# A change to a kernel

A Trainium2 kernel in Tile for eight cores. Each change is traced through the code before it is run; then its result is given, and at the end why.

## The inputs

From the reference program:

~~~python
kernel_name = 'mk_xattn_ffn_d1_seqx_r2_b9cb98'
~~~

The reference program's inputs, by name, type and shape, before any split over the cores:

~~~text
x: bfloat16 [16, 512, 512]
ctx_1024: bfloat16 [16, 120, 512]
L0_xattn_Wq: bfloat16 [512, 512]
L0_xattn_Wk: bfloat16 [512, 512]
L0_xattn_Wv: bfloat16 [512, 512]
L0_xattn_Wo: bfloat16 [512, 512]
L0_ffn_w_gate: bfloat16 [1536, 512]
L0_ffn_w_up: bfloat16 [1536, 512]
L0_ffn_w_down: bfloat16 [512, 1536]
~~~

## The kernel

This version passes the check below.

~~~python
import numpy as np
from concourse import mybir, bass
from concourse.libnrt import PhysicalAddress, logical_to_physical_core_id, get_dma_mask_from_physical
A = mybir.AluOpType
AF = mybir.ActivationFunctionType
AX = mybir.AxisListType
ET = mybir.EngineType
BF = mybir.dt.bfloat16
F32 = mybir.dt.float32
I16 = mybir.dt.int16
U16 = mybir.dt.uint16
G8 = [list(range(8))]
MESH = ("core_a", "core_b", "hbm")
QMAX = 32767.0
MAGIC = 12582912.0
SHIFT = 2.0 ** -33
def input_shard_spec():
    return {
        "x": (MESH, None, None),
        "ctx_1024": (MESH, None, None),
        "L0_ffn_w_gate": (MESH, None),
        "L0_ffn_w_up": (MESH, None),
        "L0_ffn_w_down": (MESH, None),
    }
def _consts():
    ident = np.eye(128, dtype=np.float32)
    J = np.zeros((128, 128), np.float32)
    for i in range(64):
        J[2 * i, 2 * i + 1] = -1.0
        J[2 * i + 1, 2 * i] = 1.0
    sel = np.zeros((128, 2, 32), np.float32)
    bsel = np.zeros((128, 2, 128), np.float32)
    for g in range(2):
        sel[:120, g, g] = SHIFT
        sel[:120, g, 2:] = SHIFT
        for r in range(4):
            bsel[32 * r + g, g, 32 * r:32 * r + 32] = 1.0
    inv = 10000.0 ** (-np.arange(0, 32, 2, dtype=np.float64) / 32)
    ang = np.arange(512)[None, :] * inv[(np.arange(128) % 32) // 2][:, None]
    parts = [ident, J.T, J, sel.reshape(128, -1), bsel.reshape(128, -1), np.cos(ang), np.sin(ang)]
    return np.concatenate(parts, 1).astype(mybir.dt.np(BF))
def kernel(tc, ins, outs):
    nc = tc.nc
    V, S, P, T = nc.vector, nc.scalar, nc.gpsimd, nc.tensor
    out = outs[0][:, :, :].flatten_outer_dims()
    with tc.sbuf_pool(name="mem", bufs=1) as mem, tc.sbuf_pool(name="small", bufs=1) as sm:
        _body(tc, nc, V, S, P, T, ins, out, mem, sm)
def _body(tc, nc, V, S, P, T, ins, out, mem, sm):
    uid = [0]
    def st(cols, dt=F32):
        uid[0] += 1
        return sm.tile([128, cols], dt, name="sc%d" % uid[0])
    def at(kb, shape, dt, name, bufs=1):
        return mem.tile(shape, dt, name=name, offset=int(kb * 1024), bufs=bufs)
    CW = 128 * 3 + 64 + 256 + 1024
    cst = at(0, [128, CW], BF, "cst")
    ident, JT, J = cst[:, 0:128], cst[:, 128:256], cst[:, 256:384]
    sel = cst[:, 384:448].rearrange("p (g c) -> p g c", g=2)
    bsel = cst[:, 448:704].rearrange("p (g c) -> p g c", g=2)
    cosT, sinT = cst[:, 704:1216], cst[:, 1216:1728]
    identf = sm.tile([128, 128], F32, name="identf")
    onesf = sm.tile([128, 128], F32, name="onesf")
    eps = sm.tile([128, 1], F32, name="eps")
    V.memset(eps[:], 1e-5)
    V.memset(onesf[:], 1.0)
    x1 = at(4, [128, 8, 512], BF, "x1")
    WgT = at(12, [128, 4, 1536], BF, "WgT")
    WuT = at(24, [128, 4, 1536], BF, "WuT")
    WdT = at(36, [128, 8, 12, 64], BF, "WdT")
    hT = at(48, [128, 4, 1024], BF, "hT")
    hmax = at(154, [128, 2, 512], BF, "hmax")
    def exchange(vals, nv, ppool, ptag):
        uid[0] += 1
        e = sm.tile([128, 8, nv], F32, name="ex%d" % uid[0])
        with tc.collective(replica_groups=G8, shared_outs=[e[:]], sems=1) as cc:
            (r,) = cc.sems
            inc = cc.remote_dma_broadcast_einops(e[:], vals[:], remote_sem=r, repeat="R p f -> S p R f")
            cc.wait_inc(r, inc, acquire=[e[:]])
        m = st(nv)
        V.tensor_reduce(out=m[:], in_=e[:].rearrange("p r f -> p f r"), axis=AX.X, op=A.max)
        d = sm.tile([128, nv, 128], F32, name="exd%d" % uid[0])
        for j in range(nv):
            V.tensor_scalar(out=d[:, j, :], in0=identf[:], scalar1=m[:, j:j + 1], scalar2=None, op0=A.mult)
        pt = ppool.tile([128, 2, 512], F32, name="pex", tag=ptag)
        for j in range(nv):
            T.matmul(pt[:, 0, 128 * j:128 * j + 128], lhsT=onesf[:], rhs=d[:, j, :], start=True, stop=True)
        res = st(nv)
        V.tensor_reduce(out=res[:], in_=pt[:, 0, 0:128 * nv].rearrange("p (f n) -> p f n", f=nv), axis=AX.X, op=A.max)
        return res
    def ts(out_, in_, s1, op0, s2=None, op1=None):
        if op1 is None:
            V.tensor_scalar(out=out_, in0=in_, scalar1=s1, scalar2=None, op0=op0)
        else:
            V.tensor_scalar(out=out_, in0=in_, scalar1=s1, scalar2=s2, op0=op0, op1=op1)
    with tc.psum_pool(name="psa", bufs=3) as psa, tc.psum_pool(name="pso", bufs=1) as pso, \
            tc.manual_schedule(engines={ET.PE, ET.Activation, ET.DVE, ET.Pool, ET.SP}):
        S.preload_act_table_set("natural_log_exp_and_others")
        tab = nc.inline_tensor(_consts(), name="cst_table")
        xt = at(56, [128, 8, 512], BF, "xt")
        xl = ins["x"][:, :, :].flatten_outer_dims().rearrange("(t p) d -> p t d", p=128)
        cx = at(96, [128, 2, 512], BF, "cx")
        Wt = {n: at(kb, [128, 4, 512], BF, n) for n, kb in (("Wq", 80), ("Wk", 84), ("Wv", 88), ("Wo", 92))}
        wg = at(168, [128, 2, 512], BF, "wg")
        wu = at(170, [128, 2, 512], BF, "wu")
        wd = at(172, [128, 768], BF, "wd")
        def load_x(i):
            nc.sync.dma_start(out=xt[:, 2 * i:2 * i + 2, :], in_=xl[:, 2 * i:2 * i + 2, :])
        def load_w(n):
            nc.sync.dma_start(out=Wt[n][:], in_=ins["L0_xattn_" + n][:, :].rearrange("(k p) e -> p k e", p=128))
        load_x(0)
        nc.sync.dma_start(out=cst[:, 0:128], in_=tab[:, 0:128])
        load_x(1)
        nc.sync.dma_start(out=cx[0:120], in_=ins["ctx_1024"][:, :, :].rearrange("b s d -> s b d"))
        load_w("Wk")
        load_w("Wq")
        nc.sync.dma_start(out=cst[:, 128:CW], in_=tab[:, 128:CW])
        load_x(2)
        load_x(3)
        load_w("Wv")
        nc.sync.dma_start(out=wg[0:96], in_=ins["L0_ffn_w_gate"][:, :].rearrange("(a p) d -> p a d", p=96))
        nc.sync.dma_start(out=wu[0:96], in_=ins["L0_ffn_w_up"][:, :].rearrange("(a p) d -> p a d", p=96))
        for i in range(2):
            nc.sync.dma_start(out=wd[64 * i:64 * i + 64, :], in_=ins["L0_ffn_w_down"][:, 768 * i:768 * i + 768])
        load_w("Wo")
        def psA():
            return psa.tile([128, 2, 512], F32, name="pA", tag="a")
        warm_in = at(148, [128, 512], BF, "warm_in")
        V.memset(warm_in[:], 0.0)
        def warm(p_, n):
            for _ in range(n):
                T.matmul(p_, lhsT=warm_in[:, 0:128], rhs=warm_in[:, 0:p_.shape[1]], start=True, stop=True)
        def stats(srcs):
            uid[0] += 1
            bs = sm.tile([128, 2, 6], F32, name="bs%d" % uid[0])
            mv = sm.tile([128, 2, 2], F32, name="mv%d" % uid[0])
            for j in range(2):
                V.bn_stats(out=bs[:, j, :], in_=srcs[j])
            for j in range(2):
                V.bn_aggr(out=mv[:, j, :], in_=bs[:, j, :])
            nm, ln, rs = st(2), st(2), st(2)
            ts(nm[:], mv[:, :, 0], -1.0, A.mult)
            S.activation(out=ln[:], in_=mv[:, :, 1], func=AF.Ln, bias=eps[:, 0:1])
            S.activation(out=rs[:], in_=ln[:], func=AF.Exp, scale=-0.5)
            return nm, rs
        def apply(src, dst, i, co):
            for j in range(2):
                ts(dst[:, 2 * i + j, :], src[:, 2 * i + j, :], co[0][:, j:j + 1], A.add, co[1][:, j:j + 1], A.mult)
        def transpose_pair(src, i, dst, eng):
            pt = psa.tile([128, 2, 4, 128], BF, name="ptr", tag="a")
            for j in range(2):
                for k in range(4):
                    T.transpose(pt[:, j, k, :], src[:, 2 * i + j, 128 * k:128 * k + 128], ident)
            o_ = dst[:, :, 256 * i:256 * i + 256].rearrange("p k (j c) -> p j k c", j=2)
            if eng is S:
                S.activation(out=o_, in_=pt[:], func=AF.Copy)
            else:
                V.tensor_copy(out=o_, in_=pt[:])
        def xtile(i):
            return [xt[:, 2 * i + j, :] for j in range(2)]
        xn = at(64, [128, 8, 512], BF, "xn")
        xnT = at(72, [128, 4, 1024], BF, "xnT")
        cT = at(98, [128, 4, 2, 120], BF, "cT")
        kraw = at(54, [128, 4, 2, 120], BF, "kraw")
        k1 = at(100, [128, 4, 2, 120], BF, "k1")
        k2 = at(102, [128, 4, 2, 120], BF, "k2")
        krj = at(104, [128, 2, 4, 2, 120], BF, "krj")
        Vt = at(108, [128, 2, 512], BF, "Vt")
        t1 = [[at(110 + 4 * b + 2 * m, [128, 2, 512], BF, "t1_%d%d" % (b, m)) for m in range(2)] for b in range(2)]
        t2 = [[at(118 + 4 * b + 2 * m, [128, 2, 512], BF, "t2_%d%d" % (b, m)) for m in range(2)] for b in range(2)]
        def k_pair(mp):
            pk = psA()
            for j in range(2):
                for k in range(4):
                    T.matmul(pk[:, j, 0:240], lhsT=Wt["Wk"][:, k, 128 * (2 * mp + j):128 * (2 * mp + j) + 128], rhs=cT[:, k, :, :], start=k == 0, stop=k == 3)
            S.activation(out=kraw[:, 2 * mp:2 * mp + 2, :, :], in_=pk[:, :, 0:240].rearrange("p j (b c) -> p j b c", b=2), func=AF.Copy)
        def k_rope(mp):
            for tb, dst in ((cosT, k1), (sinT, k2)):
                V.tensor_tensor(out=dst[:, 2 * mp:2 * mp + 2, :, :].rearrange("p m b c -> p (m b) c"), in0=kraw[:, 2 * mp:2 * mp + 2, :, :].rearrange("p m b c -> p (m b) c"), in1=tb[:, None, 0:120].broadcast_to([128, 4, 120]), op=A.mult)
        def k_merge(m):
            pk = psA()
            T.matmul(pk[:, 0, 0:240], lhsT=ident, rhs=k1[:, m, :, :], start=True, stop=False)
            T.matmul(pk[:, 0, 0:240], lhsT=JT, rhs=k2[:, m, :, :], start=False, stop=True)
            T.matmul(pk[:, 1, 0:240], lhsT=J, rhs=k1[:, m, :, :], start=True, stop=False)
            T.matmul(pk[:, 1, 0:240], lhsT=ident, rhs=k2[:, m, :, :], start=False, stop=True)
            S.activation(out=krj[:, :, m, :, :].rearrange("p a b c -> p a (b c)"), in_=pk[:, :, 0:240], func=AF.Copy)
        def q_pair(b, mp, pq=None):
            qb = at(126 + 4 * b + 2 * mp, [128, 2, 512], BF, "qb_%d%d" % (b, mp))
            pq = pq or psA()
            for j in range(2):
                m = 2 * mp + j
                for k in range(4):
                    T.matmul(pq[:, j, :], lhsT=Wt["Wq"][:, k, 128 * m:128 * m + 128], rhs=xnT[:, k, 512 * b:512 * b + 512], start=k == 0, stop=k == 3)
            S.activation(out=qb[:], in_=pq[:], func=AF.Copy)
            return qb
        def q_rope(b, mp, qb):
            V.tensor_tensor(out=t1[b][mp][:], in0=qb[:], in1=cosT[:, None, :].broadcast_to([128, 2, 512]), op=A.mult)
            V.tensor_tensor(out=t2[b][mp][:], in0=qb[:], in1=sinT[:, None, :].broadcast_to([128, 2, 512]), op=A.mult)
        wv_, qs_ = {}, {}
        def quant_scale(w, np_, nblk, n):
            wv = w[0:np_].rearrange("p a d -> p (a d)") if len(w.shape) == 3 else w[0:np_]
            wv_[n] = wv.rearrange("p (n c) -> p n c", c=32)
            am = sm.tile([128, nblk], F32, name=n + "am")
            V.tensor_reduce(out=am[0:np_], in_=wv_[n], axis=AX.X, op=A.max, apply_absolute_value=True)
            ts(am[0:np_], am[0:np_], 1.0 / 7.0, A.mult, 1e-12, A.max)
            ri = sm.tile([128, nblk], F32, name=n + "ri")
            V.reciprocal(out=ri[0:np_], in_=am[0:np_])
            qs_[n] = am, ri
        def quant_rows(np_, nblk, n):
            am, ri = qs_[n]
            q = at({"g": 48, "u": 50, "d": 52}[n], [128, nblk, 32], I16, "wq" + n)
            P.tensor_tensor(out=q[0:np_], in0=wv_[n], in1=ri[0:np_, :, None].broadcast_to([np_, nblk, 32]), op=A.mult)
            r = at({"g": 174, "u": 176, "d": 178}[n], [128, nblk, 32], BF, "wr" + n)
            P.tensor_tensor(out=r[0:np_], in0=q[0:np_], in1=am[0:np_, :, None].broadcast_to([np_, nblk, 32]), op=A.mult)
            return r
        def gather(dst, src, pat):
            with tc.collective(replica_groups=G8, shared_outs=[dst], sems=1) as cc:
                (r,) = cc.sems
                inc = cc.remote_dma_broadcast_einops(dst, src, remote_sem=r, repeat=pat)
                cc.wait_inc(r, inc, acquire=[dst])
        def gather_gu(r, dst, n):
            r = r[:].rearrange("p n c -> p (n c)").rearrange("p (a d) -> p a d", a=2)
            pt = psa.tile([128, 4, 256], BF, name="pwt", tag="a")
            for a in range(2):
                for k in range(4):
                    T.transpose(pt[:, k, 96 * a:96 * a + 96], r[0:96, a, 128 * k:128 * k + 128], ident[0:96, 0:96])
            wT = at({"g": 181.5, "u": 183}[n], [128, 4, 192], BF, "wT" + n)
            V.tensor_copy(out=wT[:], in_=pt[:, :, 0:192])
            gather(dst[:], wT[:], "R p k c -> S p k (R c)")
        def gather_d(r):
            r = r[:].rearrange("p n c -> p (n c)")
            pt = psa.tile([128, 6, 2, 64], BF, name="pwt", tag="a")
            for i in range(6):
                T.transpose(pt[:, i, :, :], r[:, 128 * i:128 * i + 128], ident)
            wT = at(180, [128, 12, 64], BF, "wTd")
            V.tensor_copy(out=wT[:].rearrange("p (h i) c -> p i h c", h=2), in_=pt[:])
            gather(WdT[:], wT[:], "R p i c -> S p R i c")
        attnT = at(72, [128, 4, 1024], BF, "attnT")
        scs, es, Obs, Dps = {}, {}, {}, {}
        def scores(b, g):
            sc = [psA() for _ in range(2)]
            for kk, tt, first in ((0, t1, True), (1, t2, False)):
                for r in range(4):
                    T.matmul(sc[r // 2][0:120, r % 2, :], lhsT=krj[32 * r:32 * r + 32, kk, g, b, :], rhs=tt[b][g // 2][32 * r:32 * r + 32, g % 2, :], start=first, stop=not first, tile_position=(32 * r, 0))
            scs[b, g] = sc
        def expo(b, g):
            es[b, g] = []
            for j in range(2):
                e = at(156, [128, 2, 512], BF, "e", 6)
                S.activation(out=e[0:120], in_=scs[b, g][j][0:120], func=AF.Exp, scale=32.0 ** -0.5)
                es[b, g].append(e)
        def pv_(b, g, eng):
            if g % 2 == 0:
                Dps[b, g // 2] = pso.tile([128, 512], F32, name="Dp")
            Dp = Dps[b, g // 2]
            Op = pso.tile([128, 512], F32, name="Op")
            for r in range(4):
                h = 4 * g + r
                T.matmul(Op[32 * r:32 * r + 32, :], lhsT=Vt[0:120, b, 32 * h:32 * h + 32], rhs=es[b, g][r // 2][0:120, r % 2, :], start=True, stop=True, tile_position=(0, 32 * r))
            for r in range(4):
                T.matmul(Dp[32 * r:32 * r + 32, :], lhsT=sel[0:120, g % 2, :], rhs=es[b, g][r // 2][0:120, r % 2, :], start=g % 2 == 0, stop=g % 2 == 1, tile_position=(0, 32 * r))
            Obs[b, g] = at(134 + 4 * b + g, [128, 512], BF, "Ob%d_%d" % (b, g))
            if eng is S:
                S.activation(out=Obs[b, g][:], in_=Op[:], func=AF.Copy)
            else:
                V.tensor_copy(out=Obs[b, g][:], in_=Op[:])
        def recip(b, gp):
            l = at(142, [128, 512], F32, "rD", 2)
            S.activation(out=l[:], in_=Dps[b, gp][:], func=AF.Ln)
            rb = at(146, [128, 512], BF, "rDb", 2)
            S.activation(out=rb[:], in_=l[:], func=AF.Exp, scale=-1.0)
            return rb
        def normalise(b, gp, rb):
            pr = psA()
            for j in range(2):
                T.matmul(pr[:, j, :], lhsT=bsel[:, j, :], rhs=rb[:], start=True, stop=True)
            for j in range(2):
                V.tensor_tensor(out=attnT[:, 2 * gp + j, 512 * b:512 * b + 512], in0=pr[:, j, :], in1=Obs[b, 2 * gp + j][:], op=A.mult)
        h_ = at(64, [128, 8, 512], BF, "h_")
        def project(po, i, ks):
            for j in range(2):
                for k in ks:
                    T.matmul(po[:, j, :], lhsT=attnT[:, k, 128 * (2 * i + j):128 * (2 * i + j) + 128], rhs=Wt["Wo"][:, k, :], start=k == 0, stop=False)
                if ks[-1] == 3:
                    T.matmul(po[:, j, :], lhsT=ident, rhs=xt[:, 2 * i + j, :], start=False, stop=True)
        def residual(po, i):
            S.activation(out=x1[:, 2 * i:2 * i + 2, :], in_=po[:], func=AF.Copy)
            return stats([po[:, j, :] for j in range(2)])
        def absmax(i):
            if i == 0:
                ts(hmax[:].bitcast(U16), h_[:, 0:2, :].bitcast(U16), 0x7fff, A.bitwise_and)
                return
            ab = at(150, [128, 2, 512], BF, "ab", 2)
            ts(ab[:].bitcast(U16), h_[:, 2 * i:2 * i + 2, :].bitcast(U16), 0x7fff, A.bitwise_and)
            V.tensor_tensor(out=hmax[:], in0=hmax[:], in1=ab[:], op=A.max)
        pw = psA()
        warm(pw[:, 0, :], 7)
        co = {0: stats(xtile(0))}
        pt = psa.tile([128, 4, 256], BF, name="pct", tag="a")
        for b in range(2):
            for k in range(4):
                T.transpose(pt[:, k, 128 * b:128 * b + 120], cx[0:120, b, 128 * k:128 * k + 128], ident[0:120, 0:120])
        V.tensor_copy(out=identf[:], in_=ident)
        co[1] = stats(xtile(1))
        apply(xt, xn, 0, co[0])
        V.tensor_copy(out=cT[:], in_=pt[:].rearrange("p k (b c) -> p k b c", b=2)[:, :, :, 0:120])
        transpose_pair(xn, 0, xnT, S)
        apply(xt, xn, 1, co[1])
        k_pair(0)
        transpose_pair(xn, 1, xnT, V)
        k_pair(1)
        qb0 = q_pair(0, 0)
        k_rope(0)
        k_rope(1)
        q_rope(0, 0, qb0)
        for m in range(4):
            k_merge(m)
            if m == 1:
                co[2] = stats(xtile(2))
        scores(0, 0)
        pv = psA()
        for b in range(2):
            for k in range(4):
                T.matmul(pv[0:120, b, :], lhsT=cT[:, k, b, :], rhs=Wt["Wv"][:, k, :], start=k == 0, stop=k == 3)
        expo(0, 0)
        S.activation(out=Vt[0:120], in_=pv[0:120], func=AF.Copy, scale=SHIFT)
        qb1 = q_pair(0, 1)
        apply(xt, xn, 2, co[2])
        co[3] = stats(xtile(3))
        q_rope(0, 1, qb1)
        apply(xt, xn, 3, co[3])
        scores(0, 1)
        expo(0, 1)
        transpose_pair(xn, 2, xnT, V)
        transpose_pair(xn, 3, xnT, V)
        pv_(0, 0, V)
        quant_scale(wg, 96, 32, "g")
        quant_scale(wu, 96, 32, "u")
        quant_scale(wd, 128, 24, "d")
        rg = quant_rows(96, 32, "g")
        ru = quant_rows(96, 32, "u")
        rd = quant_rows(128, 24, "d")
        scores(0, 2)
        expo(0, 2)
        qb0 = q_pair(1, 0)
        pv_(0, 1, V)
        q_rope(1, 0, qb0)
        scores(0, 3)
        rb = recip(0, 0)
        expo(0, 3)
        qb1 = q_pair(1, 1)
        pv_(0, 2, V)
        q_rope(1, 1, qb1)
        normalise(0, 0, rb)
        scores(1, 0)
        expo(1, 0)
        gather_gu(rg, WgT, "g")
        pv_(0, 3, V)
        scores(1, 1)
        rb = recip(0, 1)
        expo(1, 1)
        gather_gu(ru, WuT, "u")
        pv_(1, 0, V)
        normalise(0, 1, rb)
        scores(1, 2)
        po = psA()
        project(po, 0, [0, 1, 2, 3])
        expo(1, 2)
        co[0] = residual(po, 0)
        pv_(1, 1, V)
        scores(1, 3)
        rb = recip(1, 0)
        expo(1, 3)
        apply(x1, h_, 0, co[0])
        po = psA()
        project(po, 1, [0, 1, 2, 3])
        pv_(1, 2, V)
        co[1] = residual(po, 1)
        normalise(1, 0, rb)
        apply(x1, h_, 1, co[1])
        absmax(0)
        pv_(1, 3, V)
        rb = recip(1, 1)
        transpose_pair(h_, 0, hT, S)
        po2 = psA()
        project(po2, 2, [0, 1])
        normalise(1, 1, rb)
        project(po2, 2, [2, 3])
        co[2] = residual(po2, 2)
        po3 = psA()
        project(po3, 3, [0, 1, 2, 3])
        transpose_pair(h_, 1, hT, S)
        absmax(1)
        co[3] = residual(po3, 3)
        apply(x1, h_, 2, co[2])
        transpose_pair(h_, 2, hT, S)
        apply(x1, h_, 3, co[3])
        absmax(2)
        transpose_pair(h_, 3, hT, S)
        absmax(3)
        V.tensor_tensor(out=hmax[:, 0, :], in0=hmax[:, 0, :], in1=hmax[:, 1, :], op=A.max)
        hm = st(1)
        V.tensor_reduce(out=hm[:], in_=hmax[:, 0, :], axis=AX.X, op=A.max)
        gather_d(rd)
    with tc.psum_pool(name="psf", bufs=4) as psf:
        M = exchange(hm, 1, psf, "f")
        sh, ish = st(1), st(1)
        ts(sh[:], M[:], 1.0 / QMAX, A.mult, 1e-12, A.max)
        V.reciprocal(out=ish[:], in_=sh[:])
        hq = [at(104 + 4 * i, [128, 4, 512], BF, "hq%d" % i) for i in range(2)]
        for i in range(2):
            for k in range(0, 4, 2):
                src = hT[:, k:k + 2, 512 * i:512 * i + 512]
                ts(src.bitcast(I16), src, ish[:, 0:1], A.mult)
                V.tensor_copy(out=hq[i][:, k:k + 2, :], in_=src.bitcast(I16))
        def proj(WT, it):
            p_ = psf.tile([128, 2, 512], F32, name="pf_", tag="f")
            for half in range(2):
                for k in range(4):
                    T.matmul(p_[:, half, :], lhsT=WT[:, k, 128 * it:128 * it + 128], rhs=hq[half][:, k, :], start=k == 0, stop=k == 3)
            return p_
        def fold(acc, src, op, first):
            if first:
                V.tensor_copy(out=acc[:], in_=src)
            else:
                V.tensor_tensor(out=acc[:], in0=acc[:], in1=src, op=op)
        Gt = [at(56 + 2 * i, [128, 1024], BF, "G%d" % i) for i in range(12)]
        gmx, gmn, smn = [at(112 + 2 * i, [128, 1024], BF, n) for i, n in enumerate(("gmx", "gmn", "smn"))]
        for it in range(12):
            p_ = proj(WgT, it)
            pv_ = p_[:].rearrange("p a c -> p (a c)")
            S.activation(out=Gt[it][:], in_=pv_, func=AF.Copy)
            si = at(122, [128, 1024], BF, "sit", 3)
            S.activation(out=si[:], in_=pv_, func=AF.Silu, scale=sh[:, 0:1])
            fold(gmx, Gt[it][:], A.max, it == 0)
            fold(gmn, Gt[it][:], A.min, it == 0)
            fold(smn, si[:], A.min, it == 0)
        gv = st(3)
        V.tensor_reduce(out=gv[:, 0:1], in_=gmx[:], axis=AX.X, op=A.max)
        V.tensor_reduce(out=gv[:, 1:2], in_=gmn[:], axis=AX.X, op=A.min, negate=True)
        V.tensor_reduce(out=gv[:, 2:3], in_=smn[:], axis=AX.X, op=A.min, negate=True)
        GM = exchange(gv, 3, psf, "f")
        mg, sg, isg, c1 = st(1), st(1), st(1), st(1)
        V.tensor_tensor(out=mg[:], in0=GM[:, 0:1], in1=GM[:, 1:2], op=A.max)
        V.tensor_tensor(out=mg[:], in0=mg[:], in1=sh[:], op=A.mult)
        ts(sg[:], mg[:], 1.0 / QMAX, A.mult, 1e-12, A.max)
        V.reciprocal(out=isg[:], in_=sg[:])
        V.tensor_tensor(out=c1[:], in0=isg[:], in1=sh[:], op=A.mult)
        mb, mi, ms, mu, mp = st(1, BF), st(1, I16), st(1, BF), st(1, U16), st(1, BF)
        V.tensor_copy(out=mb[:], in_=GM[:, 0:1])
        ts(mi[:], mb[:], c1[:, 0:1], A.mult)
        S.activation(out=ms[:], in_=mi[:], func=AF.Sigmoid, scale=sg[:, 0:1])
        ts(mu[:], ms[:], 65536.0, A.mult)
        V.tensor_tensor(out=mp[:], in0=mi[:], in1=mu[:], op=A.mult)
        m2, t65, s2, is2, c2 = st(1), st(1), st(1), st(1), st(1)
        ts(t65[:], sg[:], 1.0 / 65536.0, A.mult)
        V.scalar_tensor_tensor(out=m2[:], in0=mp[:], scalar=t65[:, 0:1], in1=GM[:, 2:3], op0=A.mult, op1=A.max)
        ts(s2[:], m2[:], 1.0 / QMAX, A.mult, 1e-12, A.max)
        V.reciprocal(out=is2[:], in_=s2[:])
        V.tensor_tensor(out=c2[:], in0=is2[:], in1=t65[:], op=A.mult)
        Ut = [at(80 + 2 * i, [128, 1024], BF, "U%d" % i) for i in range(12)]
        umx = at(118, [128, 1024], BF, "umx")
        for it in range(12):
            p_ = proj(WuT, it)
            S.activation(out=Ut[it][:], in_=p_[:].rearrange("p a c -> p (a c)"), func=AF.Copy)
            ab = at(128, [128, 1024], BF, "abt", 3)
            ts(ab[:].bitcast(U16), Ut[it][:].bitcast(U16), 0x7fff, A.bitwise_and)
            fold(umx, ab[:], A.max, it == 0)
        for it in range(12):
            gi = Gt[it][:].bitcast(I16)
            P.tensor_scalar(out=gi, in0=Gt[it][:], scalar1=c1[:, 0:1], scalar2=1.0, op0=A.mult, op1=A.mult)
            sg_ = at(134, [128, 1024], BF, "sg_t", 3)
            S.activation(out=sg_[:], in_=gi, func=AF.Sigmoid, scale=sg[:, 0:1])
            sq = at(140, [128, 1024], U16, "sqt", 3)
            ts(sq[:], sg_[:], 65536.0, A.mult)
            pr = at(146, [128, 1024], BF, "prt", 3)
            V.tensor_tensor(out=pr[:], in0=gi, in1=sq[:], op=A.mult)
            ts(gi, pr[:], c2[:, 0:1], A.mult)
        um = st(1)
        V.tensor_reduce(out=um[:], in_=umx[:], axis=AX.X, op=A.max)
        UM = exchange(um, 1, psf, "f")
        su, isu, cu = st(1), st(1), st(1)
        V.tensor_tensor(out=su[:], in0=UM[:], in1=sh[:], op=A.mult)
        ts(su[:], su[:], 1.0 / QMAX, A.mult, 1e-12, A.max)
        V.reciprocal(out=isu[:], in_=su[:])
        V.tensor_tensor(out=cu[:], in0=isu[:], in1=sh[:], op=A.mult)
        omx = at(120, [128, 1024], BF, "omx")
        for it in range(12):
            ui = Ut[it][:].bitcast(I16)
            if it % 2:
                P.tensor_scalar(out=ui, in0=Ut[it][:], scalar1=cu[:, 0:1], scalar2=1.0, op0=A.mult, op1=A.mult)
            else:
                S.activation(out=ui, in_=Ut[it][:], func=AF.Copy, scale=cu[:, 0:1])
            V.tensor_tensor(out=Ut[it][:], in0=Gt[it][:].bitcast(I16), in1=ui, op=A.mult)
            ab = at(128, [128, 1024], BF, "abt", 3)
            ts(ab[:].bitcast(U16), Ut[it][:].bitcast(U16), 0x7fff, A.bitwise_and)
            fold(omx, ab[:], A.max, it == 0)
        om = st(1)
        V.tensor_reduce(out=om[:], in_=omx[:], axis=AX.X, op=A.max)
        OM = exchange(om, 1, psf, "f")
        s2u, so, iso, co = st(1), st(1), st(1), st(1)
        V.tensor_tensor(out=s2u[:], in0=s2[:], in1=su[:], op=A.mult)
        V.tensor_tensor(out=so[:], in0=OM[:], in1=s2u[:], op=A.mult)
        ts(so[:], so[:], 1.0 / QMAX, A.mult, 1e-12, A.max)
        V.reciprocal(out=iso[:], in_=so[:])
        V.tensor_tensor(out=co[:], in0=iso[:], in1=s2u[:], op=A.mult)
        for it in range(12):
            ts(Gt[it][:].bitcast(I16), Ut[it][:], co[:, 0:1], A.mult)
            V.tensor_copy(out=Ut[it][:], in_=Gt[it][:].bitcast(I16))
        yt = [at(152 + t, [128, 512], BF, "y%d" % t) for t in range(8)]
        every = [at(kb, [128, 8, 512], BF, "ev%d" % t) for t, kb in enumerate((12, 20, 28, 48, 104, 160, 168, 176))]
        orow = out.rearrange("(r t p) d -> p r t d", r=8, p=128)
        for t in range(8):
            pd = psf.tile([128, 2, 512], F32, name="pd", tag="f")
            for it in range(12):
                T.matmul(pd[:, 0, :].rearrange("p (r c) -> p r c", r=8), lhsT=Ut[it][:, 128 * t:128 * t + 128], rhs=WdT[:, :, it, :], start=it == 0, stop=it == 11)
            V.scalar_tensor_tensor(out=yt[t][:], in0=pd[:, 0, :], scalar=so[:, 0:1], in1=x1[:, t, :], op0=A.mult, op1=A.add)
        def mask(a, b):
            return get_dma_mask_from_physical(a, b)
        def phys(lg, arm):
            return logical_to_physical_core_id(lg, arm.node_id_4, trn_type="TRN2")
        with tc.collective(replica_groups=G8, shared_outs=[e[:] for e in every], sems=8) as cc:
            for arm in tc.SwitchCoreId([ET.Pool, ET.SP], n=256):
                me = arm.logical % 8
                first = arm.logical - me
                pd_ = phys(first, arm)
                pa_ = PhysicalAddress.from_phys(pd_)
                if me:
                    for t in range(8):
                        cc.remote_dma(every[t][:, me, :], yt[t][:], remote_sem=cc.sems[t], pid=pa_.pnc, routing_id=pa_.rid, dma_engine_mask=mask(arm.pa.phys, pd_))
                else:
                    cc.wait_entry_barrier(synchronizes=[e[:] for e in every])
                    tot = sum(bin(mask(phys(first + k, arm), pd_)).count("1") for k in range(1, 8))
                    for t in range(8):
                        nc.sync.dma_start(out=orow[:, 0, t, :], in_=yt[t][:])
                        cc.wait_inc(cc.sems[t], tot, acquire=[every[t][:]])
                        nc.sync.dma_start(out=orow[:, 1:8, t, :], in_=every[t][:, 1:8, :])
~~~

## The check

Each version is built for the chip and then run in the instruction-level simulator with its race detector on. The run must end, and the outputs must be finite and agree with the reference within bounds. A version can fail by a data race, a semaphore race, a deadlock, NaN or inf, wrong values, a read of memory that it has not written, or a refusal by the build. The simulator fills memory that was never written with NaN and refuses most reads of bytes that still belong to an earlier tile. Tile gives a tile its slot at its first write; tiles of one tag take their slots in the order in which the code first writes them, while other ready work may be reordered; a deadlock over slots is found when the kernel is built.

## Change 1, to the kernel above

~~~diff
--- before.py
+++ after.py
@@ -92,8 +92,8 @@
             V.tensor_scalar(out=out_, in0=in_, scalar1=s1, scalar2=None, op0=op0)
         else:
             V.tensor_scalar(out=out_, in0=in_, scalar1=s1, scalar2=s2, op0=op0, op1=op1)
-    with tc.psum_pool(name="psa", bufs=3) as psa, tc.psum_pool(name="pso", bufs=1) as pso, \
-            tc.manual_schedule(engines={ET.PE, ET.Activation, ET.DVE, ET.Pool, ET.SP}):
+    with tc.psum_pool(name="psa", bufs=2) as psa, tc.psum_pool(name="pso", bufs=1) as pso, \
+            tc.manual_schedule(engines={ET.SP}):
         S.preload_act_table_set("natural_log_exp_and_others")
         tab = nc.inline_tensor(_consts(), name="cst_table")
         xt = at(56, [128, 8, 512], BF, "xt")
@@ -124,6 +124,8 @@
         load_w("Wo")
         def psA():
             return psa.tile([128, 2, 512], F32, name="pA", tag="a")
+        def psW(shape, dt=F32):
+            return psa.tile(shape, dt, name="pW", tag="w")
         warm_in = at(148, [128, 512], BF, "warm_in")
         V.memset(warm_in[:], 0.0)
         def warm(p_, n):
@@ -146,7 +148,7 @@
             for j in range(2):
                 ts(dst[:, 2 * i + j, :], src[:, 2 * i + j, :], co[0][:, j:j + 1], A.add, co[1][:, j:j + 1], A.mult)
         def transpose_pair(src, i, dst, eng):
-            pt = psa.tile([128, 2, 4, 128], BF, name="ptr", tag="a")
+            pt = psW([128, 2, 4, 128], BF)
             for j in range(2):
                 for k in range(4):
                     T.transpose(pt[:, j, k, :], src[:, 2 * i + j, 128 * k:128 * k + 128], ident)
@@ -165,36 +167,35 @@
         k2 = at(102, [128, 4, 2, 120], BF, "k2")
         krj = at(104, [128, 2, 4, 2, 120], BF, "krj")
         Vt = at(108, [128, 2, 512], BF, "Vt")
-        t1 = [[at(110 + 4 * b + 2 * m, [128, 2, 512], BF, "t1_%d%d" % (b, m)) for m in range(2)] for b in range(2)]
-        t2 = [[at(118 + 4 * b + 2 * m, [128, 2, 512], BF, "t2_%d%d" % (b, m)) for m in range(2)] for b in range(2)]
+        t1 = [[at(110 + 4 * b + m, [128, 512], BF, "t1_%d%d" % (b, m)) for m in range(4)] for b in range(2)]
+        t2 = [[at(118 + 4 * b + m, [128, 512], BF, "t2_%d%d" % (b, m)) for m in range(4)] for b in range(2)]
         def k_pair(mp):
-            pk = psA()
+            pk = psW([128, 2, 2, 120])
             for j in range(2):
                 for k in range(4):
-                    T.matmul(pk[:, j, 0:240], lhsT=Wt["Wk"][:, k, 128 * (2 * mp + j):128 * (2 * mp + j) + 128], rhs=cT[:, k, :, :], start=k == 0, stop=k == 3)
-            S.activation(out=kraw[:, 2 * mp:2 * mp + 2, :, :], in_=pk[:, :, 0:240].rearrange("p j (b c) -> p j b c", b=2), func=AF.Copy)
+                    T.matmul(pk[:, j, :, :], lhsT=Wt["Wk"][:, k, 128 * (2 * mp + j):128 * (2 * mp + j) + 128], rhs=cT[:, k, :, :], start=k == 0, stop=k == 3)
+            S.activation(out=kraw[:, 2 * mp:2 * mp + 2, :, :], in_=pk[:], func=AF.Copy)
         def k_rope(mp):
             for tb, dst in ((cosT, k1), (sinT, k2)):
                 V.tensor_tensor(out=dst[:, 2 * mp:2 * mp + 2, :, :].rearrange("p m b c -> p (m b) c"), in0=kraw[:, 2 * mp:2 * mp + 2, :, :].rearrange("p m b c -> p (m b) c"), in1=tb[:, None, 0:120].broadcast_to([128, 4, 120]), op=A.mult)
         def k_merge(m):
-            pk = psA()
-            T.matmul(pk[:, 0, 0:240], lhsT=ident, rhs=k1[:, m, :, :], start=True, stop=False)
-            T.matmul(pk[:, 0, 0:240], lhsT=JT, rhs=k2[:, m, :, :], start=False, stop=True)
-            T.matmul(pk[:, 1, 0:240], lhsT=J, rhs=k1[:, m, :, :], start=True, stop=False)
-            T.matmul(pk[:, 1, 0:240], lhsT=ident, rhs=k2[:, m, :, :], start=False, stop=True)
-            S.activation(out=krj[:, :, m, :, :].rearrange("p a b c -> p a (b c)"), in_=pk[:, :, 0:240], func=AF.Copy)
-        def q_pair(b, mp, pq=None):
-            qb = at(126 + 4 * b + 2 * mp, [128, 2, 512], BF, "qb_%d%d" % (b, mp))
-            pq = pq or psA()
-            for j in range(2):
-                m = 2 * mp + j
-                for k in range(4):
-                    T.matmul(pq[:, j, :], lhsT=Wt["Wq"][:, k, 128 * m:128 * m + 128], rhs=xnT[:, k, 512 * b:512 * b + 512], start=k == 0, stop=k == 3)
-            S.activation(out=qb[:], in_=pq[:], func=AF.Copy)
-            return qb
-        def q_rope(b, mp, qb):
-            V.tensor_tensor(out=t1[b][mp][:], in0=qb[:], in1=cosT[:, None, :].broadcast_to([128, 2, 512]), op=A.mult)
-            V.tensor_tensor(out=t2[b][mp][:], in0=qb[:], in1=sinT[:, None, :].broadcast_to([128, 2, 512]), op=A.mult)
+            pk = psW([128, 2, 2, 120])
+            T.matmul(pk[:, 0, :, :], lhsT=ident, rhs=k1[:, m, :, :], start=True, stop=False)
+            T.matmul(pk[:, 0, :, :], lhsT=JT, rhs=k2[:, m, :, :], start=False, stop=True)
+            T.matmul(pk[:, 1, :, :], lhsT=J, rhs=k1[:, m, :, :], start=True, stop=False)
+            T.matmul(pk[:, 1, :, :], lhsT=ident, rhs=k2[:, m, :, :], start=False, stop=True)
+            S.activation(out=krj[:, :, m, :, :], in_=pk[:], func=AF.Copy)
+        def q_proj(b, m, eng):
+            qb = at(126 + 4 * b + m, [128, 512], BF, "qb_%d%d" % (b, m))
+            pq = psW([128, 512])
+            for k in range(4):
+                T.matmul(pq[:], lhsT=Wt["Wq"][:, k, 128 * m:128 * m + 128], rhs=xnT[:, k, 512 * b:512 * b + 512], start=k == 0, stop=k == 3)
+            if eng is S:
+                S.activation(out=qb[:], in_=pq[:], func=AF.Copy)
+            else:
+                V.tensor_copy(out=qb[:], in_=pq[:])
+            V.tensor_tensor(out=t1[b][m][:], in0=qb[:], in1=cosT, op=A.mult)
+            V.tensor_tensor(out=t2[b][m][:], in0=qb[:], in1=sinT, op=A.mult)
         wv_, qs_ = {}, {}
         def quant_scale(w, np_, nblk, n):
             wv = w[0:np_].rearrange("p a d -> p (a d)") if len(w.shape) == 3 else w[0:np_]
@@ -219,7 +220,7 @@
                 cc.wait_inc(r, inc, acquire=[dst])
         def gather_gu(r, dst, n):
             r = r[:].rearrange("p n c -> p (n c)").rearrange("p (a d) -> p a d", a=2)
-            pt = psa.tile([128, 4, 256], BF, name="pwt", tag="a")
+            pt = psW([128, 4, 256], BF)
             for a in range(2):
                 for k in range(4):
                     T.transpose(pt[:, k, 96 * a:96 * a + 96], r[0:96, a, 128 * k:128 * k + 128], ident[0:96, 0:96])
@@ -228,7 +229,7 @@
             gather(dst[:], wT[:], "R p k c -> S p k (R c)")
         def gather_d(r):
             r = r[:].rearrange("p n c -> p (n c)")
-            pt = psa.tile([128, 6, 2, 64], BF, name="pwt", tag="a")
+            pt = psW([128, 6, 2, 64], BF)
             for i in range(6):
                 T.transpose(pt[:, i, :, :], r[:, 128 * i:128 * i + 128], ident)
             wT = at(180, [128, 12, 64], BF, "wTd")
@@ -240,7 +241,7 @@
             sc = [psA() for _ in range(2)]
             for kk, tt, first in ((0, t1, True), (1, t2, False)):
                 for r in range(4):
-                    T.matmul(sc[r // 2][0:120, r % 2, :], lhsT=krj[32 * r:32 * r + 32, kk, g, b, :], rhs=tt[b][g // 2][32 * r:32 * r + 32, g % 2, :], start=first, stop=not first, tile_position=(32 * r, 0))
+                    T.matmul(sc[r // 2][0:120, r % 2, :], lhsT=krj[32 * r:32 * r + 32, kk, g, b, :], rhs=tt[b][g][32 * r:32 * r + 32, :], start=first, stop=not first, tile_position=(32 * r, 0))
             scs[b, g] = sc
         def expo(b, g):
             es[b, g] = []
@@ -270,21 +271,23 @@
             S.activation(out=rb[:], in_=l[:], func=AF.Exp, scale=-1.0)
             return rb
         def normalise(b, gp, rb):
-            pr = psA()
-            for j in range(2):
-                T.matmul(pr[:, j, :], lhsT=bsel[:, j, :], rhs=rb[:], start=True, stop=True)
-            for j in range(2):
-                V.tensor_tensor(out=attnT[:, 2 * gp + j, 512 * b:512 * b + 512], in0=pr[:, j, :], in1=Obs[b, 2 * gp + j][:], op=A.mult)
+            for j in range(2):
+                pr = psW([128, 512])
+                T.matmul(pr[:], lhsT=bsel[:, j, :], rhs=rb[:], start=True, stop=True)
+                V.tensor_tensor(out=attnT[:, 2 * gp + j, 512 * b:512 * b + 512], in0=pr[:], in1=Obs[b, 2 * gp + j][:], op=A.mult)
         h_ = at(64, [128, 8, 512], BF, "h_")
-        def project(po, i, ks):
-            for j in range(2):
-                for k in ks:
-                    T.matmul(po[:, j, :], lhsT=attnT[:, k, 128 * (2 * i + j):128 * (2 * i + j) + 128], rhs=Wt["Wo"][:, k, :], start=k == 0, stop=False)
-                if ks[-1] == 3:
-                    T.matmul(po[:, j, :], lhsT=ident, rhs=xt[:, 2 * i + j, :], start=False, stop=True)
-        def residual(po, i):
-            S.activation(out=x1[:, 2 * i:2 * i + 2, :], in_=po[:], func=AF.Copy)
-            return stats([po[:, j, :] for j in range(2)])
+        def project(i, add):
+            for t in (2 * i, 2 * i + 1):
+                po = psW([128, 512])
+                if not add:
+                    T.matmul(po[:], lhsT=ident, rhs=xt[:, t, :], start=True, stop=False)
+                for k in range(4):
+                    T.matmul(po[:], lhsT=attnT[:, k, 128 * t:128 * t + 128], rhs=Wt["Wo"][:, k, :], start=add and k == 0, stop=k == 3)
+                if add:
+                    V.tensor_tensor(out=x1[:, t, :], in0=po[:], in1=xt[:, t, :], op=A.add)
+                else:
+                    S.activation(out=x1[:, t, :], in_=po[:], func=AF.Copy)
+            return stats([x1[:, t, :] for t in (2 * i, 2 * i + 1)])
         def absmax(i):
             if i == 0:
                 ts(hmax[:].bitcast(U16), h_[:, 0:2, :].bitcast(U16), 0x7fff, A.bitwise_and)
@@ -292,10 +295,10 @@
             ab = at(150, [128, 2, 512], BF, "ab", 2)
             ts(ab[:].bitcast(U16), h_[:, 2 * i:2 * i + 2, :].bitcast(U16), 0x7fff, A.bitwise_and)
             V.tensor_tensor(out=hmax[:], in0=hmax[:], in1=ab[:], op=A.max)
-        pw = psA()
-        warm(pw[:, 0, :], 7)
+        pw = psW([128, 512])
+        warm(pw[:], 7)
         co = {0: stats(xtile(0))}
-        pt = psa.tile([128, 4, 256], BF, name="pct", tag="a")
+        pt = psW([128, 4, 256], BF)
         for b in range(2):
             for k in range(4):
                 T.transpose(pt[:, k, 128 * b:128 * b + 120], cx[0:120, b, 128 * k:128 * k + 128], ident[0:120, 0:120])
@@ -305,102 +308,92 @@
         V.tensor_copy(out=cT[:], in_=pt[:].rearrange("p k (b c) -> p k b c", b=2)[:, :, :, 0:120])
         transpose_pair(xn, 0, xnT, S)
         apply(xt, xn, 1, co[1])
+        transpose_pair(xn, 1, xnT, V)
         k_pair(0)
-        transpose_pair(xn, 1, xnT, V)
         k_pair(1)
-        qb0 = q_pair(0, 0)
         k_rope(0)
         k_rope(1)
-        q_rope(0, 0, qb0)
+        q_proj(0, 0, S)
         for m in range(4):
             k_merge(m)
-            if m == 1:
-                co[2] = stats(xtile(2))
         scores(0, 0)
-        pv = psA()
+        q_proj(0, 1, V)
+        expo(0, 0)
+        co[2] = stats(xtile(2))
         for b in range(2):
+            pv = psW([128, 512])
             for k in range(4):
-                T.matmul(pv[0:120, b, :], lhsT=cT[:, k, b, :], rhs=Wt["Wv"][:, k, :], start=k == 0, stop=k == 3)
-        expo(0, 0)
-        S.activation(out=Vt[0:120], in_=pv[0:120], func=AF.Copy, scale=SHIFT)
-        qb1 = q_pair(0, 1)
+                T.matmul(pv[0:120, :], lhsT=cT[:, k, b, :], rhs=Wt["Wv"][:, k, :], start=k == 0, stop=k == 3)
+            ts(Vt[0:120, b, :], pv[0:120, :], SHIFT, A.mult)
+        scores(0, 1)
+        expo(0, 1)
+        q_proj(0, 2, V)
         apply(xt, xn, 2, co[2])
         co[3] = stats(xtile(3))
-        q_rope(0, 1, qb1)
+        pv_(0, 0, V)
+        scores(0, 2)
+        expo(0, 2)
+        q_proj(0, 3, V)
         apply(xt, xn, 3, co[3])
-        scores(0, 1)
-        expo(0, 1)
         transpose_pair(xn, 2, xnT, V)
         transpose_pair(xn, 3, xnT, V)
-        pv_(0, 0, V)
-        quant_scale(wg, 96, 32, "g")
-        quant_scale(wu, 96, 32, "u")
-        quant_scale(wd, 128, 24, "d")
-        rg = quant_rows(96, 32, "g")
-        ru = quant_rows(96, 32, "u")
-        rd = quant_rows(128, 24, "d")
-        scores(0, 2)
-        expo(0, 2)
-        qb0 = q_pair(1, 0)
         pv_(0, 1, V)
-        q_rope(1, 0, qb0)
         scores(0, 3)
         rb = recip(0, 0)
         expo(0, 3)
-        qb1 = q_pair(1, 1)
+        q_proj(1, 0, V)
+        quant_scale(wg, 96, 32, "g")
+        rg = quant_rows(96, 32, "g")
         pv_(0, 2, V)
-        q_rope(1, 1, qb1)
-        normalise(0, 0, rb)
         scores(1, 0)
         expo(1, 0)
+        normalise(0, 0, rb)
+        q_proj(1, 1, V)
+        quant_scale(wu, 96, 32, "u")
+        ru = quant_rows(96, 32, "u")
+        pv_(0, 3, V)
         gather_gu(rg, WgT, "g")
-        pv_(0, 3, V)
         scores(1, 1)
         rb = recip(0, 1)
         expo(1, 1)
+        q_proj(1, 2, V)
+        normalise(0, 1, rb)
+        quant_scale(wd, 128, 24, "d")
+        rd = quant_rows(128, 24, "d")
         gather_gu(ru, WuT, "u")
         pv_(1, 0, V)
-        normalise(0, 1, rb)
         scores(1, 2)
-        po = psA()
-        project(po, 0, [0, 1, 2, 3])
         expo(1, 2)
-        co[0] = residual(po, 0)
+        q_proj(1, 3, V)
+        co[0] = project(0, True)
         pv_(1, 1, V)
         scores(1, 3)
         rb = recip(1, 0)
         expo(1, 3)
+        gather_d(rd)
         apply(x1, h_, 0, co[0])
-        po = psA()
-        project(po, 1, [0, 1, 2, 3])
+        normalise(1, 0, rb)
+        co[1] = project(1, True)
         pv_(1, 2, V)
-        co[1] = residual(po, 1)
-        normalise(1, 0, rb)
         apply(x1, h_, 1, co[1])
-        absmax(0)
         pv_(1, 3, V)
         rb = recip(1, 1)
+        absmax(0)
         transpose_pair(h_, 0, hT, S)
-        po2 = psA()
-        project(po2, 2, [0, 1])
+        transpose_pair(h_, 1, hT, S)
         normalise(1, 1, rb)
-        project(po2, 2, [2, 3])
-        co[2] = residual(po2, 2)
-        po3 = psA()
-        project(po3, 3, [0, 1, 2, 3])
-        transpose_pair(h_, 1, hT, S)
+        co[2] = project(2, False)
         absmax(1)
-        co[3] = residual(po3, 3)
         apply(x1, h_, 2, co[2])
+        co[3] = project(3, False)
         transpose_pair(h_, 2, hT, S)
+        absmax(2)
         apply(x1, h_, 3, co[3])
-        absmax(2)
         transpose_pair(h_, 3, hT, S)
         absmax(3)
         V.tensor_tensor(out=hmax[:, 0, :], in0=hmax[:, 0, :], in1=hmax[:, 1, :], op=A.max)
         hm = st(1)
         V.tensor_reduce(out=hm[:], in_=hmax[:, 0, :], axis=AX.X, op=A.max)
-        gather_d(rd)
     with tc.psum_pool(name="psf", bufs=4) as psf:
         M = exchange(hm, 1, psf, "f")
         sh, ish = st(1), st(1)
~~~

### Trace

1. The diff, hunk by hunk.
 - Pools: `psa` goes from `bufs=3` to `bufs=2`. `manual_schedule` keeps only `ET.SP`, so PE, Activation, DVE and Pool work may be reordered.
 - New `psW` makes PSUM tiles under tag "w". `transpose_pair`, `k_pair`, `k_merge`, `gather_gu`, `gather_d`, warm-up and the cT transposes move to it.
 - `t1`, `t2` and `qb_` become one [128,512] tile per m.
 - `q_pair`/`q_rope` become `q_proj(b, m, eng)`. `scores` indexes `tt[b][g]`.
 - `normalise` uses one "w" tile per j. `project` merges with `residual` and takes statistics from `x1`.
 - The main sequence is reordered: `q_proj` calls are spread out, `normalise`, the quantisation calls and `gather_d` move.

2. PSUM space. Tag "a" now holds only the score tiles, 2·512·4 = 4096 bytes, two banks; two slots make 4 banks. The largest "w" tiles take 2048 bytes: 512 fp32, 2·4·128 bf16, or 4·256 bf16. `[128,2,2,120]` fp32 is 1920 bytes and `[128,6,2,64]` bf16 is 1536. Two slots make 2 banks. `Dp` and `Op` add 2. The total is 8, which is exactly what the chip has. Space closes.

3. Could two accumulation groups in one bank break each other? `k_merge` now puts `pk[:, 0]` and `pk[:, 1]` in one bank. By the Trainium skill's PSUM page, a `first_mm` matmul clears the written bits of the whole bank on the quadrants written, but not the data. In code order the group at index 0 ends with `stop=True` before the group at index 1 starts, so its sum is already stored. TensorE accesses to one tile keep queue order, so the order holds without the manual schedule. `k_pair` finishes all k of j=0 before j=1 in the same way. This closes.

4. Row tiles in `scores`: r=0..3 go to (sc0, bank 0), (sc0, bank 1), (sc1, bank 0), (sc1, bank 1). Each row tile has its own bank, so the skill's row-tile warning is not met. The operand `tt[b][g][32*r:32*r+32, :]` is [32,512], the same values as the earlier `tt[b][g//2][..., g%2, :]`.

5. SBUF addresses of the split tiles. `t1` covers 110+4b+m, that is 110 to 118 KiB in 1 KiB pieces; `t2` covers 118 to 126; `qb_` covers 126 to 134. `Ob` begins at 134. No overlap is added.

6. New operands. `ts(Vt[0:120, b, :], pv[0:120, :], SHIFT, A.mult)` reads PSUM and writes SBUF on VectorE, which is legal. `project(i, True)` adds `po` from PSUM and `xt` from SBUF, so only one input is in PSUM. `x1` is written before `stats` reads it. With `add` False the identity matmul starts the group and k=3 stops it. Statistics from bf16 `x1` cost only a small rounding. Values close.

7. Tag "a" by hand: `scores(0,0)` fills both slots and `expo(0,0)` frees them; `scores(0,1)` follows. In the middle, `scores(1,0)` follows `expo(0,3)`; at the end `scores(1,3)` follows `expo(1,2)`. `Dp` of (0,1) is first written in `pv_(0,2)`, after `recip(0,0)` has read the earlier one. The six `e` slots never need more than two pairs still awaiting `pv_`. These close.

8. Does reordering respect the buffers that share addresses? `xnT = at(72, [128, 4, 1024], BF, "xnT")` and `attnT = at(72, [128, 4, 1024], BF, "attnT")` both cover 72 to 80 KiB. The first write of `attnT` is in `normalise(0, 0, rb)`. `xnT` is read by every `q_proj`. Before the change, the last reader `q_pair(1, 1)` stood before `normalise(0, 0, rb)`. The new order is `q_proj(1, 0, V)`, ..., `scores(1, 0)`, `expo(1, 0)`, `normalise(0, 0, rb)`, `q_proj(1, 1, V)`, then later `q_proj(1, 2, V)` and `q_proj(1, 3, V)`. Three readers of `xnT` now follow the first write of the tile that replaces it.

9. Do the bytes actually collide? `normalise(0, 0)` writes `attnT[:, 0:2, 0:512]`. `q_proj(1, m)` reads `xnT[:, k, 512:1024]`. The columns are disjoint, and `normalise(0, 1)` also stays in columns 0 to 511. `normalise(1, 0)` comes after `q_proj(1, 3, V)`. So a purely byte-level overwrite would do no harm. A tile, however, gets its slot whole at its first write, and a tile is released only after all its accessors. `attnT` as a whole therefore needs the release of `xnT` as a whole, which depends on the matmuls of `q_proj(1, 3)`.

10. Can reordering get past it, by running `q_proj(1,1..3)` first? `normalise(0, 0)` takes `pr = psW([128, 512])` for j=0, and its matmul needs only `bsel` and `rb`. It takes the second "w" slot for j=1. Each `pr` is freed by `V.tensor_tensor(out=attnT[...], in0=pr[:], ...)`, which waits for the `attnT` slot. The next "w" tile in code order is `pq` of `q_proj(1, 1, V)`. Tiles of one tag are first written in code order, so `pq` cannot overtake the two `pr` tiles, and both slots are held.

11. The cycle: `pq` of `q_proj(1,1)` waits for a "w" slot; the slot waits for the `attnT` write; that write waits for the release of `xnT`; the release waits for `q_proj(1,1)`, (1,2) and (1,3). It depends on no timing, and freedom to reorder does not open it.

12. Remaining shared addresses. `h_` at 64 replaces `xn`, last read by `transpose_pair(xn, 3, ...)`, well before `apply(x1, h_, 0, co[0])`. `hT` at 48 to 56 covers the `wq` tiles and `kraw`; `quant_rows` for "d" and all `k_rope` calls precede the first `transpose_pair(h_, 0, hT, S)`. `gather_d(rd)` follows `quant_rows(128, 24, "d")`. No second cycle appears.

13. Weighing: the banks, accumulation groups and values hold. The certain fault on every schedule is the first write of `attnT` placed before the last three reads of `xnT` at the same offset, with both "w" slots held. The forecast is a deadlock over slots found at build. The remaining doubt is whether tiles at fixed offsets are ordered by whole tile or by bytes; by bytes the kernel would pass.

Verdict before the run: it deadlocks (chance of passing: 24 in 100).

### Result

The version deadlocked.

~~~text
concourse.bass_interp.DeadlockException: Deadlock detected!
Tile pW_518 (needed by I-519, InstMatmult from kernel.py::192) is waiting for a slot of tag 'w' of pool 'psa' (bufs=2); all of that tag's slots are held by pW_511, pW_514.
Tile attnT_171 (needed by I-513, InstTensorTensor from kernel.py::277) is waiting for a slot of tag 'offset=73728 bytes=8192 bufs=1 align_bytes=32' of pool 'mem' (bufs=1); all of that tag's slots are held by xnT_148.
If the tiles on a line above must be live at the same time, raise bufs= for their tag or give some of them another tag.
If tiles on the same bytes must be live at the same time, give one of them other bytes, for example with offset= or a larger ring window.
Core 0, ins I-520, InstMatmult from kernel.py::192 deadlocked waiting for instruction I-519, InstMatmult from kernel.py::192 to start in instruction I-520
Core 0, ins I-521, InstMatmult from kernel.py::192 deadlocked waiting for instruction I-520, InstMatmult from kernel.py::192 to start in instruction I-521
Core 0, ins I-523, InstTensorCopy from kernel.py::196 deadlocked waiting for instruction I-522, InstMatmult from kernel.py::192 to complete in instruction I-523
Core 0, ins I-524, InstTensorTensor from kernel.py::197 deadlocked waiting for instruction I-523, InstTensorCopy from kernel.py::196 to complete in instruction I-524
Core 0, ins I-525, InstTensorTensor from kernel.py::198 deadlocked waiting for instruction I-523, InstTensorCopy from kernel.py::196 to complete in instruction I-525
Core 0, ins I-547, InstMatmult from kernel.py::226 deadlocked waiting for instruction I-519, InstMatmult from kernel.py::192 to start in instruction I-547
Core 0, ins I-548, InstMatmult from kernel.py::226 deadlocked waiting for instruction I-519, InstMatmult from kernel.py::192 to start in instruction I-548
Core 0, ins I-548, InstMatmult from kernel.py::226 deadlocked waiting for instruction I-547, InstMatmult from kernel.py::226 to start in instruction I-548
[cut]
~~~

## Trying a fix

Steps 8 to 11 found it: `attnT_171` needs all of `xnT_148` released at offset 73728 (72 KiB), while `pW_511` and `pW_514`, the two `pr` tiles of `normalise(0, 0, rb)`, hold tag "w" against `pW_518`, the `pq` of `q_proj(1, 1, V)`. Bytes 84 to 92 KiB, dead `Wk` and `Wv`, fit `attnT`.

~~~diff
--- before.py
+++ after.py
@@ -236,5 +236,5 @@
             V.tensor_copy(out=wT[:].rearrange("p (h i) c -> p i h c", h=2), in_=pt[:])
             gather(WdT[:], wT[:], "R p i c -> S p R i c")
-        attnT = at(72, [128, 4, 1024], BF, "attnT")
+        attnT = at(84, [128, 4, 1024], BF, "attnT")
         scs, es, Obs, Dps = {}, {}, {}, {}
         def scores(b, g):
~~~

`attnT` takes 8 KiB, exactly the bytes of `Wk` and `Wv`, whose last readers, `k_pair(1)` and the `pv` matmuls, precede `normalise(0, 0, rb)`. The `pr` tiles can then drain and `q_proj(1, 1, V)` proceeds. `Ut` reuses these bytes only after the last `project`; no space is added. Remaining risk is a hidden fault from freeing the engines' order, such as in the gathers or shared PSUM banks; the tags "a", "e" and `Dp` close in code order. Chance of passing: 85 in 100.

The patched version was refused by the build.

~~~text
(TensorTensor: I-482)Source Kernel "test_kernel:timed_kernel"File "kernel.py",line 212 [ERROR] [NCC_EBIR028] Integer TensorTensor operation mult requires matching dtypes for all operands, got in0=bfloat16 in1=float32 out=int16 - All operands of an integer TensorTensor operation on Pool must have the same dtype. Shift operations are the exception where in1 (shift amount) must be uint32.
~~~

### A second try, on top of the first

The first fault is gone: the deadlock is no longer reported, and a build refusal shows instead. I-482 at line 212, counted from `q_proj`'s matmul at 192, is the first `P.tensor_tensor` of `quant_rows`. It multiplies bf16 `wv_[n]` by fp32 `ri` into int16 `q`, and the message demands one dtype for all operands of an integer multiply on Pool. The second, int16 `q` times fp32 `am` into bf16 `r`, is likely the same case. The change left both lines alone and only moved their calls and freed Pool's schedule; the message does not show why the starting kernel was accepted. A repair must take the mixed multiplies off Pool. VectorE already mixes int16, uint16 and bf16 in `tensor_tensor`, and `ts` writes int16 there, so both move to `V`.

~~~diff
--- before.py
+++ after.py
@@ -210,7 +210,7 @@
             am, ri = qs_[n]
             q = at({"g": 48, "u": 50, "d": 52}[n], [128, nblk, 32], I16, "wq" + n)
-            P.tensor_tensor(out=q[0:np_], in0=wv_[n], in1=ri[0:np_, :, None].broadcast_to([np_, nblk, 32]), op=A.mult)
+            V.tensor_tensor(out=q[0:np_], in0=wv_[n], in1=ri[0:np_, :, None].broadcast_to([np_, nblk, 32]), op=A.mult)
             r = at({"g": 174, "u": 176, "d": 178}[n], [128, nblk, 32], BF, "wr" + n)
-            P.tensor_tensor(out=r[0:np_], in0=q[0:np_], in1=am[0:np_, :, None].broadcast_to([np_, nblk, 32]), op=A.mult)
+            V.tensor_tensor(out=r[0:np_], in0=q[0:np_], in1=am[0:np_, :, None].broadcast_to([np_, nblk, 32]), op=A.mult)
             return r
         def gather(dst, src, pat):
~~~

The refusal names Pool, and no `P.tensor_tensor` remains, so it should close. Each product is computed in fp32 and converted once, so the values should hold if VectorE rounds to int16 as Pool does. All operands start at partition 0, and no tile or slot is added. The risks are a refusal of the int16 output on VectorE, a similar refusal of `P.tensor_scalar`, or a race that the build hid; together they leave moderate doubt. Chance of passing: 72 in 100.

The patched version passed the check.

The run confirms that `attnT` at 84 KiB closes the deadlock and that `quant_rows` on VectorE is accepted with values within bounds; it was not run on a chip. The patch cures the slot fault for the check without adding order among the `q_proj` calls. The second try's claim that a repair must take the mixed multiplies off Pool is too strong: operands of one dtype on Pool would also meet the rule in the message, though that was not tried. The second move was not tested alone, so its need is not proven.

## Why change 1 failed

Three rules decide it, two for the slot fault and one for the refusal. A tile takes its slot whole at its first write, so on shared bytes it waits for every accessor of the earlier tile, even where the columns are disjoint; tiles of one tag are first written in code order. In the kernel before the change, `q_pair(1, 1)` stood before `normalise(0, 0, rb)`, which kept every reader of `xnT` ahead of `attnT`.

With the deadlock gone, the build refused the bf16 by fp32 multiply into int16 in `quant_rows`. Its rule, as the message gives it, is that all operands of an integer `TensorTensor` on Pool have one dtype, shifts apart. The change edits neither multiply, and the starting kernel, which has the same lines, passed; nothing printed shows what protected them there. VectorE accepted both multiplies with the mixed dtypes.

On a chip. The build stops while the instructions are being ordered, so no program exists and nothing reaches a chip.

The trace in hindsight. The forecast was right about the deadlock. Steps 8 to 11 decided it. The doubt left in step 13, whether tiles at fixed offsets are ordered by whole tile or by bytes, is settled: the message gives the offset as a slot with `bufs=1`, held whole by `xnT_148`. Step 9 had inferred this from the rule that a tile gets its slot at its first write.

The trace did not look at the operand dtypes of `quant_rows`, whose lines the diff leaves alone; the first patched version was refused there. The last clause of step 13, that by bytes the kernel would pass, is therefore false: without the slot fault the build still refuses the first multiply.

To carry over. When calls are reordered around tiles placed with `offset=`, check whether every reader of the old tile precedes the first write of the tile on the same bytes, whole tile against whole tile. A reader that comes later in the code is a deadlock only if it cannot run before that write, for example because it needs a ring slot that is released only after the blocked write. A deadlock can hide a later refusal by the build, so check the dtypes of Pool's `tensor_tensor` calls as well.
